# A change to a kernel

A Trainium2 kernel in Tile for eight cores. Each change is traced through the code before it is run; then its result is given, and at the end why.

## The inputs

From the reference program:

~~~python
kernel_name = 'mk_seq_preln_d1_jaxref_r8_300691'
~~~

The reference program's inputs, by name, type and shape, before any split over the cores:

~~~text
L0_attn_x: bfloat16 [16, 256, 128]
L0_attn_W_qkv: bfloat16 [128, 384]
L0_attn_ln_gamma: bfloat16 [8]
L0_attn_ln_beta: bfloat16 [8]
L0_attn_W_proj: bfloat16 [128, 128]
L0_attn_b_proj: bfloat16 [128]
L0_ffn_Wqkv: bfloat16 [6, 128, 3072]
L0_ffn_q_scale: bfloat16 [6, 64]
L0_ffn_k_scale: bfloat16 [6, 64]
L0_ffn_Wo: bfloat16 [6, 1024, 128]
L0_ffn_ln_g: bfloat16 [6, 128]
L0_ffn_ln_b: bfloat16 [6, 128]
L0_ffn_W1: bfloat16 [6, 128, 682]
L0_ffn_b1: bfloat16 [6, 682]
L0_ffn_W2: bfloat16 [6, 341, 128]
L0_ffn_b2: bfloat16 [6, 128]
~~~

## The kernel

This version passes the check below. Lines that stand in the diff are not repeated here, as marked.

~~~python
import math
import numpy as np
import concourse.tile as tile
from concourse import mybir
BF = mybir.dt.bfloat16
F32 = mybir.dt.float32
A = mybir.AluOpType
F = mybir.ActivationFunctionType
# ... lines 9 to 14 stand in the diff
def input_shard_spec():
    return {"L0_attn_x": (("core_a", "core_b", "hbm"), None, None)}
def _tables():
    half = np.arange(0, 64, 2, dtype=np.float64)
    inv_freq = 1.0 / 10000.0 ** (half / 64)
    t = np.arange(T, dtype=np.float64)
    ang = inv_freq[:, None] * t[None, :]
    base = (half + 0.4 * 64) / (1.4 * 64)
    power = (t - T // 2) / 16
    sc = base[:, None] ** power[None, :]
# ... lines 25 to 31 stand in the diff
    p = np.arange(128)
    ident = np.eye(128)
# ... lines 34 to 46 stand in the diff
    nxt = np.where(a[None, :] <= p[:, None] % 32, 0.0, -1e30)
    m = np.concatenate([own, nxt], 1)
    mask = np.tile(m[:, None, :], (1, 8, 1))
    mask[:, 7, 32:] = -1e30
# ... lines 51 to 58 stand in the diff
        o += v.shape[1]
    return np.concatenate([np.asarray(v, np.float32) for v in parts.values()], 1), off
def _npbf(x):
    import ml_dtypes
    return x.astype(ml_dtypes.bfloat16)
class K:
    def __init__(self, tc, ins, outs):
        self.tc, self.nc, self.ins, self.outs = tc, tc.nc, ins, outs
# ... lines 67 to 156 stand in the diff
        s0 = cp.tile([128, 32], F32, name="s0")
        nc.vector.tensor_reduce(s0[:], src, axis=mybir.AxisListType.X, op=A.add)
# ... lines 159 to 189 stand in the diff
                nc.gpsimd.tensor_tensor(
                    Ws[:, qk, :, h],
                    W[:, qk * 1024 : qk * 1024 + 1024].rearrange("p (g r h d) -> p g r h d", g=4, r=4, h=2)[:, :, :, h],
                    self.qsb[:, qk, l, h].unsqueeze(1).unsqueeze(1).broadcast_to((128, 4, 4, 32)), A.mult)
        b1 = self.lp.tile([128, 6], F32, name=n("b1e"), tag="b1e")
        pb = self.ps()
        for ag in range(2):
# ... lines 197 to 208 stand in the diff
                               reason="act table order")
    def act(self, out, in_, f, **kw):
        i = self.nc.scalar.activation(out, in_, f, **kw)
        if f in (F.Ln, F.Exp, F.Gelu):
            self.dep(i, self.tab)
            self.users.append(i)
        return i
    def table(self, name):
        i = self.nc.scalar.preload_act_table_set(name)
        for u in self.users:
            self.dep(i, u)
        if self.tab is not None:
            self.dep(i, self.tab)
        self.tab, self.users = i, []
    def ln(self, b, xb, out, g=None):
        nc = self.nc
        xc = self.ps()
        nc.tensor.matmul(xc[:, 0:T], self.c["cen"], xb, start=True, stop=True)
        sq = self.w(b, "lnsq", [T])
        self.act(sq[:], xc[:, 0:T], F.Square)
        va = self.ps()
        nc.tensor.matmul(va[:, 0:T], self.c["ones"], sq[:], start=True, stop=True)
        lg = self.w(b, "lnlg", [T], F32)
        self.act(lg[:], va[:, 0:T], F.Ln, bias=1e-5)
# ... lines 233 to 248 stand in the diff
        for t in range(2):
            nc.tensor.transpose(px[:, 128 * t : 128 * t + 128], self.xin[:, 2 * b + t, :], c["ident"])
        xT = self.w(b, "xT", [T], F32)
        nc.vector.tensor_copy(xT[:], px[:, 0:T])
# ... lines 253 to 259 stand in the diff
        qn = []
        for qk in range(2):
            pq = self.ps()
            nc.tensor.matmul(pq[:, 0:T], self.W0c[:, qk].rearrange("p h d -> p (h d)"), z[:], start=True, stop=True)
            sq = self.w(b, f"q0s{qk}", [T])
            self.act(sq[:], pq[:, 0:T], F.Square)
            pv = self.ps()
            nc.tensor.matmul(pv[:, 0:T], c["bd8"], sq[:], start=True, stop=True)
            lg = self.w(b, f"q0l{qk}", [T], F32)
            self.act(lg[:], pv[:, 0:T], F.Ln, bias=1e-5)
            rs = self.w(b, f"q0r{qk}", [T], F32)
            self.act(rs[:], lg[:], F.Exp, scale=-0.5)
            q = self.w(b, f"q0n{qk}", [T])
            nc.vector.scalar_tensor_tensor(q[:], pq[:, 0:T], gam, rs[:], A.mult, A.mult)
            qn.append(q)
        q = self.w(b, "q0f", [T])
        nc.vector.tensor_scalar(q[:], qn[0][:], bet, None, A.add)
        km = self.w(b, "k0m", [4, T])
        hmf = self.hmf
        for cc in range(4):
            nc.vector.tensor_scalar(km[:, cc], qn[1][:], bet, hmf[:, cc : cc + 1], A.add, A.mult)
        Vm = self.Vm[b]
        for w2 in range(2):
            pv = self.ps()
            nc.tensor.matmul(pv[:, 0:128], z[:, 128 * w2 : 128 * w2 + 128], self.W0[:, 256:384], start=True, stop=True)
            for cc in range(4):
                nc.scalar.activation(
                    Vm[:, w2, cc].rearrange("p (R k) -> p R k", R=4)[:, :, 8 * cc : 8 * cc + 8],
                    pv[:, 0:128].rearrange("p (R k) -> p R k", R=4)[:, :, 8 * cc : 8 * cc + 8], F.Copy)
        yield
        P = self.w(b, "P", [4, 4, 2, 64])
        S = [self.ps() for _ in range(4)]
        for cc in range(4):
            for w2 in range(2):
                for u in range(2):
                    for R in range(4):
                        t0 = 128 * w2 + 64 * u
                        nc.tensor.matmul(S[R][64 * u : 64 * u + 64, (cc * 2 + w2) * 64 : (cc * 2 + w2) * 64 + 64],
                                         km[32 * R : 32 * R + 32, cc, t0 : t0 + 64], q[32 * R : 32 * R + 32, t0 : t0 + 64],
                                         start=True, stop=True)
        for R in range(4):
            self.act(P[:, R].rearrange("p a b c -> p (a b c)"), S[R][:], F.Exp)
        yield
        O = [self.ps() for _ in range(2)]
        for od in range(2):
            for w2 in range(2):
                for cc in range(4):
                    for R in range(4):
                        for u in range(2):
                            col = od * 128 + w2 * 64
                            lh = Vm[64 * u : 64 * u + 64, w2, cc, 32 * R : 32 * R + 32] if od == 0 else \
                                c["onesc"][64 * u : 64 * u + 64, 32 * cc : 32 * cc + 32]
                            nc.tensor.matmul(O[u][32 * R : 32 * R + 32, col : col + 64], lh,
                                             P[64 * u : 64 * u + 64, R, cc, w2, :], start=cc == 0, stop=cc == 3)
        On = self.w(b, "O0n", [2, 2, 64])
        for u in range(2):
            lg = self.w(b, f"o0l{u}", [128], F32)
            self.act(lg[:], O[u][:, 128:256], F.Ln)
            rs = self.w(b, f"o0r{u}", [128], F32)
            self.act(rs[:], lg[:], F.Exp, scale=-1.0)
            nc.vector.tensor_tensor(On[:, :, u], O[u][:, 0:128].rearrange("p (w q) -> p w q", w=2),
                                    rs[:].rearrange("p (w q) -> p w q", w=2), A.mult)
        y = self.ps()
        nc.tensor.matmul(y[:, 0:T], self.Wp0[:], On[:].rearrange("p a b c -> p (a b c)"), start=True, stop=True)
        x1 = self.w(b, "x1", [T], F32)
        bp = self.vT[:, self.vi["bp"] : self.vi["bp"] + 1]
# ... lines 326 to 357 stand in the diff
            pv = self.ps()
            for wi in range(2):
                w = 2 * w2 + wi
                for r in range(4):
# ... lines 362 to 438 stand in the diff
                    nc.tensor.matmul(O[r][64 * cc : 64 * cc + 64, j * T + 32 * w : j * T + 32 * w + n],
# ... lines 440 to 495 stand in the diff
        with tc.sbuf_pool(name="cp", bufs=1) as self.cp, tc.sbuf_pool(name="lp", bufs=2) as self.lp, \
                tc.sbuf_pool(name="wp", bufs=1) as self.wp, tc.psum_pool(name="pp", bufs=4) as self.pp:
# ... lines 498 to 515 stand in the diff
                            next(s[b])
# ... lines 517 to 529 stand in the diff
~~~

## The check

Each version is built for the chip and then run in the instruction-level simulator with its race detector on. The run must end, and the outputs must be finite and agree with the reference within bounds. A version can fail by a data race, a semaphore race, a deadlock, NaN or inf, wrong values, a read of memory that it has not written, or a refusal by the build. The simulator fills memory that was never written with NaN and refuses most reads of bytes that still belong to an earlier tile. Tile gives a tile its slot at its first write; tiles of one tag take their slots in the order in which the code first writes them, while other ready work may be reordered; a deadlock over slots is found when the kernel is built.

## Change 1, to the kernel above

~~~diff
--- before.py
+++ after.py
@@ -9,6 +9,7 @@
 LNEXP = "natural_log_exp_and_others"
 GELU = "gelu_and_others"
 DEPTH = 6
+OFFSET = 6
 T = 256
 DI = 341
 CH = ((0, 128), (128, 128), (256, 85))
@@ -25,7 +26,7 @@
     c = np.cos(ang)
     tn = np.sin(ang) / c
     perm = np.arange(T).reshape(2, 4, 32).transpose(0, 2, 1).reshape(-1)
-    ctab = np.stack([c * sc, (c / sc)[:, perm]], 1)
+    ctab = np.stack([c * sc, (c / sc)[:, perm]], 1) * 1024.0
     ctab = np.tile(ctab, (4, 1, 1)).reshape(128, 2 * T)
     tk = tn[:, perm]
     ttab = np.tile(np.stack([tn, -tn, tk, -tk], 1), (4, 1, 1)).reshape(128, 4 * T)
@@ -34,13 +35,12 @@
     cen = np.eye(128) - 1.0 / 128
     ones = np.full((128, 128), 1.0 / 128)
     bd8 = (p[:, None] // 8 == p[None, :] // 8) / 8.0
-    cen8 = np.eye(128) - bd8
     j = np.arange(32)
-    oneh = np.stack([(j[None, :] == qk * 4 + p[:, None] // 32) * 1.0 for qk in range(2)], 1).reshape(128, 64)
-    selb = np.concatenate([(p[:, None] % 32 == qk * 4 + p[None, :] // 32) * 1.0 for qk in range(2)], 1)
+    oneh = (j[None, :] % 4 == p[:, None] // 32) * 1.0
+    selb = np.concatenate([(p[:, None] == 32 * g + p[None, :] // 32) * 1.0 for g in range(4)], 1)
     seld = (p[:, None] // 32 == j[None, :] % 4) * 1.0
     selr = np.concatenate(
-        [((p[:, None] % 32 == r) & ((p[:, None] // 32) % 2 == p[None, :] // 64)) * 1.0 for r in range(4)], 1
+        [(p[:, None] == 64 * (p[None, :] // 64) + 32 * jj + r) * 1.0 for r in range(4) for jj in range(2)], 1
     )
     a = np.arange(32)
     own = np.where(a[None, :] >= p[:, None] % 32, 0.0, -1e30)
@@ -51,8 +51,8 @@
     mask = mask.reshape(128, 512)
     hm = np.stack([((p // 8) % 4 == cc) * 1.0 for cc in range(4)], 1)
     onesc = np.stack([np.tile(((np.arange(32) // 8) == cc) * 1.0, (128, 1)) for cc in range(4)], 1).reshape(128, 128)
-    parts = dict(ident=ident, cen=cen, ones=ones, bd8=bd8, cen8=cen8, oneh=oneh, selb=selb, seld=seld, selr=selr,
-                 mask=mask, hm=hm, onesc=onesc, ctab=ctab, ttab=ttab)
+    parts = dict(ident=ident, cen=cen, ones=ones, bd8=bd8, hm=hm, onesc=onesc, oneh=oneh, selb=selb, seld=seld, selr=selr,
+                 mask=mask, ctab=ctab, ttab=ttab)
     off, o = {}, 0
     for k, v in parts.items():
         off[k] = (o, v.shape[1])
@@ -67,90 +67,65 @@
     def ps(self, shape=(128, 512), dt=F32, tag="ps"):
         self.n = getattr(self, "n", 0) + 1
         return self.pp.tile(list(shape), dt, name=f"ps{self.n}", tag=tag)
-    SHARE = dict(sq="sv", v="sv", rb="rC", On="kr", q0l0="fa", q0l1="fa", q0r0="fb", q0r1="fb", lnlg="fa", lnrs="fb",
-                 sm="fa", dlg="fa", o0l0="fa", o0l1="fa", o0r0="fb", o0r1="fb", lnsq="ba", q0s0="ba", q0s1="ba",
-                 q0n0="bb", q0n1="bb", xb="bc", z="bd", x1b="bc", q0f="bd2", xs="xs", xn="bc", O0n="bd", xo="bc")
+    SHARE = dict(q0l0="fa", q0l1="fa", q0r0="fb", q0r1="fb", lnlg="fa", lnrs="fb", lk="fa", lq="fa", dlg="fa",
+                 o0l0="fa", o0l1="fa", o0r0="fb", o0r1="fb", lnsq="ba", q0s0="ba", q0s1="ba", q0n0="bb", q0n1="bb",
+                 xb="bc", z="bd", x1b="bc", q0f="bd2", xn="bc", O0n="bd", xo="bc", xn0="fb", vk="v", vq="v",
+                 P="sqk", rb="sqq")
+    TWO = ("fa", "fb", "ba", "bb", "bc", "xs", "xf", "v")
     def w(self, b, name, shape, dt=BF):
         self.n = getattr(self, "n", 0) + 1
         tag = self.SHARE.get(name, name)
         return self.wp.tile([128] + list(shape), dt, name=f"{name}_{b}_{self.n}", tag=f"{tag}_{b}",
-                            bufs=2 if tag in ("fa", "fb", "ba", "bb", "xs", "xf") else 1)
+                            bufs=2 if tag in self.TWO else 1)
+    def hp(self, n=200):
+        return self.tc.high_priority(offset=n)
     def setup(self):
         nc, ins = self.nc, self.ins
         cp = self.cp
         tab, off = _tables()
         dt = nc.inline_tensor(_npbf(tab), name="ctables")
         x = ins["L0_attn_x"]
+        g = nc.gpsimd
         self.xin = cp.tile([128, 4, 128], BF, name="xin")
         nc.sync.dma_start(out=self.xin[:], in_=x[:, :, :].rearrange("b (t p) c -> p (b t) c", p=128))
         ct = cp.tile([128, tab.shape[1]], BF, name="ct")
         a0 = off["oneh"][0]
         nc.sync.dma_start(out=ct[:, 0:a0], in_=dt[:, 0:a0])
         self.W0 = cp.tile([128, 384], BF, name="W0")
-        nc.sync.dma_start(out=self.W0[:], in_=ins["L0_attn_W_qkv"][:, :])
-        nc.sync.dma_start(out=ct[:, a0:], in_=dt[:, a0:])
+        nc.scalar.dma_start(out=self.W0[:], in_=ins["L0_attn_W_qkv"][:, :])
+        self.Wp0 = cp.tile([128, 128], BF, name="Wp0")
+        nc.scalar.dma_start(out=self.Wp0[:], in_=ins["L0_attn_W_proj"][:, :])
         self.c = {k: ct[:, o : o + n] for k, (o, n) in off.items()}
-        self.Wp0 = cp.tile([128, 128], BF, name="Wp0")
-        nc.sync.dma_start(out=self.Wp0[:], in_=ins["L0_attn_W_proj"][:, :])
+        self.tabs = (ct, dt, a0)
         vec = cp.tile([96, 128], BF, name="vec")
         nc.vector.memset(vec[:], 0.0)
         self.vi = {}
-        g = nc.gpsimd
         r = 0
+        for nm, key in (("gam", "L0_attn_ln_gamma"), ("bet", "L0_attn_ln_beta")):
+            self.vi[nm] = r
+            g.dma_start(out=vec[r : r + 1, :].rearrange("o (h d) -> o h d", d=8),
+                        in_=ins[key][:].unsqueeze(0).unsqueeze(0).broadcast_to((1, 16, 8)))
+            r += 1
         def put(name, n, src, cols=(0, 128)):
             nonlocal r
             self.vi[name] = r
             g.dma_start(out=vec[r : r + n, cols[0] : cols[1]], in_=src)
             r += n
         put("bp", 1, ins["L0_attn_b_proj"][:].unsqueeze(0))
-        for nm, key in (("gam", "L0_attn_ln_gamma"), ("bet", "L0_attn_ln_beta")):
-            self.vi[nm] = r
-            g.dma_start(out=vec[r : r + 1, :].rearrange("o (h d) -> o h d", d=8),
-                        in_=ins[key][:].unsqueeze(0).unsqueeze(0).broadcast_to((1, 16, 8)))
-            r += 1
+        self.vi["qs"] = r
+        for qk, key in enumerate(("L0_ffn_q_scale", "L0_ffn_k_scale")):
+            g.dma_start(out=vec[r : r + 12, :].rearrange("a (q p) -> a q p", q=4),
+                        in_=ins[key][:, :].rearrange("l (h p) -> (l h) p", h=2).unsqueeze(1).broadcast_to((12, 4, 32)))
+            r += 12
+        qsb = cp.tile([128, 2, 6, 64], BF, name="qsb")
+        for qk, key in enumerate(("L0_ffn_q_scale", "L0_ffn_k_scale")):
+            g.dma_start(out=qsb[:, qk], in_=ins[key][:, :].unsqueeze(0).broadcast_to((128, 6, 64)))
         put("lng", 6, ins["L0_ffn_ln_g"][:, :])
         put("lnb", 6, ins["L0_ffn_ln_b"][:, :])
-        put("b2", 6, ins["L0_ffn_b2"][:, :])
         for ag in range(2):
             for c, (o, n) in enumerate(CH):
                 put(f"b1_{ag}{c}", 6, ins["L0_ffn_b1"][:, ag * DI + o : ag * DI + o + n], (0, n))
-        self.vi["qs"] = r
-        for qk, key in enumerate(("L0_ffn_q_scale", "L0_ffn_k_scale")):
-            for rr in range(4):
-                g.dma_start(out=vec[r : r + 12, 32 * rr : 32 * rr + 32],
-                            in_=ins[key][:, :].rearrange("l (h p) -> (l h) p", h=2))
-            r += 12
-        nv = r
-        qsb = cp.tile([128, 2, 6, 64], BF, name="qsb")
-        for qk, key in enumerate(("L0_ffn_q_scale", "L0_ffn_k_scale")):
-            g.dma_start(out=qsb[:, qk], in_=ins[key][:, :].unsqueeze(0).broadcast_to((128, 6, 64)))
-        pv = self.ps()
-        nc.tensor.matmul(pv[:, 0:nv], vec[0:nv, :], self.c["ident"][0:nv, 0:nv], start=True, stop=True)
-        self.vT = cp.tile([128, nv], F32, name="vT")
-        nc.vector.tensor_copy(self.vT[:], pv[:, 0:nv])
-        self.vTb = cp.tile([128, nv], BF, name="vTb")
-        nc.vector.tensor_copy(self.vTb[:], pv[:, 0:nv])
-        q0 = self.vi["qs"]
-        qv = cp.tile([128, 24], F32, name="qv")
-        t1 = cp.tile([128, 24], F32, name="t1")
-        nc.vector.tensor_tensor(t1[:], self.vT[:, q0 : q0 + 24], self.vT[:, q0 : q0 + 24], A.mult)
-        nc.vector.tensor_scalar(t1[:], t1[:], 1e-24, 2e-12, A.is_lt, A.mult)
-        nc.vector.tensor_tensor(qv[:], self.vT[:, q0 : q0 + 24], t1[:], A.add)
-        nc.vector.tensor_tensor(qv[:], qv[:], qv[:], A.mult)
-        inv = cp.tile([128, 24], F32, name="inv")
-        nc.vector.reciprocal(inv[:], qv[:])
-        self.wsel = cp.tile([128, 2, 12, 32], BF, name="wsel")
-        for qk in range(2):
-            nc.vector.tensor_tensor(
-                self.wsel[:, qk],
-                self.c["oneh"][:, qk * 32 : qk * 32 + 32].unsqueeze(1).broadcast_to((128, 12, 32)),
-                inv[:, qk * 12 : qk * 12 + 12].unsqueeze(2).broadcast_to((128, 12, 32)), A.mult)
-        t2 = cp.tile([128, 768], F32, name="t2")
-        qf = qsb[:].rearrange("p a b c -> p (a b c)")
-        nc.vector.tensor_tensor(t2[:], qf, qf, A.mult)
-        nc.vector.tensor_scalar(t2[:], t2[:], 1e-24, 2e-12, A.is_lt, A.mult)
-        self.qsb = cp.tile([128, 2, 6, 2, 32], BF, name="qsbc")
-        nc.vector.tensor_tensor(self.qsb[:].rearrange("p a b c d -> p (a b c d)"), qf, t2[:], A.add)
+        self.vec, self.nv, self.qraw = vec, r, qsb
         W0c = cp.tile([128, 2, 16, 8], BF, name="W0c")
         self.W0c = W0c
         src = self.W0[:, 0:256].rearrange("p (h d) -> p h d", d=8)
@@ -159,31 +134,77 @@
         nc.vector.tensor_scalar(s0[:], s0[:], 0.125, None, A.mult)
         nc.vector.tensor_tensor(W0c[:].rearrange("p a h d -> p (a h) d"), src,
                                 s0[:].unsqueeze(2).broadcast_to((128, 32, 8)), A.subtract)
-        self.kbd, self.Vm = [], []
+        self.hmf = cp.tile([128, 4], F32, name="hmf")
+        nc.vector.tensor_copy(self.hmf[:], self.c["hm"])
+        self.kbd, self.Vm, self.On, self.hh, self.acc = [], [], [], [], []
         for b in range(2):
             vm = cp.tile([128, 2, 4, 128], BF, name=f"Vm{b}")
-            nc.gpsimd.memset(vm[:], 0.0)
+            g.memset(vm[:].rearrange("p a b c -> p (a b c)").bitcast(F32), 0.0)
             self.Vm.append(vm)
         for b in range(2):
             kb = cp.tile([128, 4, 2, 2, 4, 128], BF, name=f"kbd{b}")
-            nc.gpsimd.memset(kb[:], 0.0)
+            (nc.vector if b == 0 else g).memset(kb[:].rearrange("p a b c d e -> p (a b c d e)").bitcast(F32), 0.0)
             self.kbd.append(kb)
+            on = cp.tile([128, 4, 2, 258], BF, name=f"On{b}")
+            g.memset(on[:, :, :, ::257], 0.0)
+            self.On.append(on)
+            hh = cp.tile([128, 3, 258], BF, name=f"hh{b}")
+            g.memset(hh[:], 0.0)
+            g.memset(hh[64:96, 2, 1:257], 1.0)
+            self.hh.append(hh)
         self.L = {}
+    def setup2(self):
+        nc, cp = self.nc, self.cp
+        nv = self.nv
+        ct, dt, a0 = self.tabs
+        nc.sync.dma_start(out=ct[:, a0:], in_=dt[:, a0:])
+        pv = self.ps()
+        nc.tensor.matmul(pv[:, 0:nv], self.vec[0:nv, :], self.c["ident"][0:nv, 0:nv], start=True, stop=True)
+        self.vT = cp.tile([128, nv], F32, name="vT")
+        nc.vector.tensor_copy(self.vT[:], pv[:, 0:nv])
+        self.vTb = cp.tile([128, nv], BF, name="vTb")
+        nc.vector.tensor_copy(self.vTb[:], pv[:, 0:nv])
+    def setup3(self):
+        nc, cp = self.nc, self.cp
+        q0 = self.vi["qs"]
+        qv = cp.tile([128, 24], F32, name="qv")
+        t1 = cp.tile([128, 24], F32, name="t1")
+        nc.vector.tensor_tensor(t1[:], self.vT[:, q0 : q0 + 24], self.vT[:, q0 : q0 + 24], A.mult)
+        nc.vector.tensor_scalar(t1[:], t1[:], 1e-24, 2e-12, A.is_lt, A.mult)
+        nc.vector.tensor_tensor(qv[:], self.vT[:, q0 : q0 + 24], t1[:], A.add)
+        nc.vector.scalar_tensor_tensor(qv[:], qv[:], 2.0**-20, qv[:], A.mult, A.mult)
+        inv = cp.tile([128, 24], F32, name="inv")
+        nc.vector.reciprocal(inv[:], qv[:])
+        self.wsel = cp.tile([128, 24, 32], BF, name="wsel")
+        nc.vector.tensor_tensor(self.wsel[:], self.c["oneh"].unsqueeze(1).broadcast_to((128, 24, 32)),
+                                inv[:].unsqueeze(2).broadcast_to((128, 24, 32)), A.mult)
+        t2 = cp.tile([128, 768], F32, name="t2")
+        qf = self.qraw[:].rearrange("p a b c -> p (a b c)")
+        nc.gpsimd.tensor_tensor(t2[:], qf, qf, A.mult)
+        nc.gpsimd.tensor_scalar(t2[:], t2[:], 1e-24, 2e-12, A.is_lt, A.mult)
+        self.qsb = cp.tile([128, 2, 6, 2, 32], BF, name="qsbc")
+        nc.gpsimd.tensor_tensor(self.qsb[:].rearrange("p a b c d -> p (a b c d)"), qf, t2[:], A.add)
     def load_layer(self, l):
         nc, ins = self.nc, self.ins
         n = lambda s: f"{s}{l}"
         W = self.lp.tile([128, 3072], BF, name=n("W"), tag="W")
         nc.sync.dma_start(out=W[:], in_=ins["L0_ffn_Wqkv"][l, :, :])
         Wo = self.lp.tile([128, 4, 2, 128], BF, name=n("Wo"), tag="Wo")
-        src = ins["L0_ffn_Wo"][l, :, :].rearrange("(j c r d) n -> c r j d n", j=2, c=2, r=4, d=64)
+        src = ins["L0_ffn_Wo"][l, :, :].rearrange("(c jr d) n -> c d jr n", c=2, jr=8, d=64)
         for c in range(2):
-            for r in range(4):
-                nc.sync.dma_start(out=Wo[64 * c : 64 * c + 64, r], in_=src[c, r].rearrange("j d n -> d j n"))
+            nc.sync.dma_start(out=Wo[64 * c : 64 * c + 64].rearrange("p r j n -> p (r j) n"), in_=src[c])
         W1 = self.lp.tile([128, 2 * DI], BF, name=n("W1"), tag="W1")
         nc.sync.dma_start(out=W1[:], in_=ins["L0_ffn_W1"][l, :, :])
         W2 = self.lp.tile([128, 3, 128], BF, name=n("W2"), tag="W2")
-        for c, (o, k) in enumerate(CH):
-            nc.sync.dma_start(out=W2[0:k, c], in_=ins["L0_ffn_W2"][l, o : o + k, :])
+        nc.sync.dma_start(out=W2[:, 0:2], in_=ins["L0_ffn_W2"][l, 0:256, :].rearrange("(c p) n -> p c n", c=2))
+        nc.sync.dma_start(out=W2[0:85, 2], in_=ins["L0_ffn_W2"][l, 256:341, :])
+        nc.sync.dma_start(out=W2[85:86, 2], in_=ins["L0_ffn_b2"][l : l + 1, :])
+        self.L[l] = dict(W=W, Wo=Wo, W1=W1, W2=W2)
+    def prep_layer(self, l):
+        nc = self.nc
+        n = lambda s: f"{s}{l}"
+        L = self.L[l]
+        W, W1 = L["W"], L["W1"]
         Ws = self.lp.tile([128, 2, 4, 2, 4, 32], BF, name=n("Ws"), tag="Ws")
         for qk in (1, 0):
             for h in range(2):
@@ -197,12 +218,13 @@
             for c, (o, k) in enumerate(CH):
                 nc.tensor.matmul(pb[0:k, ag * 3 + c : ag * 3 + c + 1], W1[:, ag * DI + o : ag * DI + o + k],
                                  self.vTb[:, self.vi["lnb"] + l : self.vi["lnb"] + l + 1], start=True, stop=True)
-        for ag in range(2):
-            for c, (o, k) in enumerate(CH):
-                vi = self.vi[f"b1_{ag}{c}"] + l
-                nc.vector.tensor_tensor(b1[0:k, ag * 3 + c : ag * 3 + c + 1], pb[0:k, ag * 3 + c : ag * 3 + c + 1],
-                                        self.vT[0:k, vi : vi + 1], A.add)
-        self.L[l] = dict(W=W, Wo=Wo, W1=W1, W2=W2, Ws=Ws, b1=b1)
+        vi = self.vi["b1_00"] + l
+        bv = b1[:].rearrange("p (a c) -> p a c", a=2)
+        pbv = pb[:, 0:6].rearrange("p (a c) -> p a c", a=2)
+        vv = self.vT[:, vi : vi + 31 : 6].rearrange("p (a c) -> p a c", a=2)
+        nc.vector.tensor_tensor(bv[:, :, 0:2], pbv[:, :, 0:2], vv[:, :, 0:2], A.add)
+        nc.vector.tensor_tensor(bv[0:85, :, 2], pbv[0:85, :, 2], vv[0:85, :, 2], A.add)
+        L["Ws"], L["b1"] = Ws, b1
     def dep(self, a, b):
         self.tc.add_manual_dep(a.ins, b.ins.name,
                                mybir.DependencyInfo(mybir.DependencyClass.NoSync, mybir.DependencyReason.DATA),
@@ -233,16 +255,9 @@
         rs = self.w(b, "lnrs", [T], F32)
         self.act(rs[:], lg[:], F.Exp, scale=-0.5)
         if g is None:
-            nc.vector.tensor_tensor(out, xc[:, 0:T], rs[:], A.mult)
+            out(xc[:, 0:T], rs[:])
         else:
             nc.vector.scalar_tensor_tensor(out, xc[:, 0:T], g, rs[:], A.mult, A.mult)
-    def shift(self, b, xf):
-        xs = self.w(b, "xs", [T])
-        nc = self.nc
-        nc.vector.tensor_copy(xs[0:64, :], xf[0:64, :])
-        nc.vector.tensor_copy(xs[64:128, 1:T], xf[64:128, 0 : T - 1])
-        nc.vector.memset(xs[64:128, 0:1], 0.0)
-        return xs
     def attn0(self, b):
         nc, c = self.nc, self.c
         px = self.ps(dt=BF, shape=(128, 1024))
@@ -253,7 +268,7 @@
         xb = self.w(b, "xb", [T])
         nc.vector.tensor_copy(xb[:], px[:, 0:T])
         z = self.w(b, "z", [T])
-        self.ln(b, xb[:], z[:])
+        self.ln(b, xb[:], lambda xc, rs: nc.vector.tensor_tensor(z[:], xc, rs, A.mult))
         yield
         gam = self.vT[:, self.vi["gam"] : self.vi["gam"] + 1]
         bet = self.vT[:, self.vi["bet"] : self.vi["bet"] + 1]
@@ -326,32 +341,84 @@
         nc.vector.scalar_tensor_tensor(x1[:], y[:, 0:T], bp, xT[:], A.add, A.add)
         x1b = self.w(b, "x1b", [T])
         nc.vector.scalar_tensor_tensor(x1b[:], y[:, 0:T], bp, xT[:], A.add, A.add)
-        xf = self.w(b, "xf", [T], F32)
-        self.ln(b, x1b[:], xf[:])
-        self.x1[b], self.xf[b] = x1, xf
+        yield
+        xf = self.w(b, "xf", [T + 1], F32)
+        xs = self.w(b, "xs", [T + 1])
+        nc.gpsimd.memset(xf[0:64, T : T + 1], 0.0)
+        nc.gpsimd.memset(xf[64:128, 0:1], 0.0)
+        def skew(xc, rs):
+            nc.vector.tensor_tensor(xf[0:64, 0:T], xc[0:64, :], rs[0:64, :], A.mult)
+            nc.vector.tensor_tensor(xf[64:128, 1 : T + 1], xc[64:128, :], rs[64:128, :], A.mult)
+            nc.vector.tensor_copy(xs[:], xf[:])
+        self.ln(b, x1b[:], skew)
+        self.x1[b], self.xf[b], self.xs[b] = x1, xf, xs
         yield
     def layer(self, b, l):
         nc, c = self.nc, self.c
         L = self.L[l]
-        xs = self.shift(b, self.xf[b])
-        xp = xs[:].rearrange("p (v w a) -> p v a w", v=2, w=4)
-        raw = self.w(b, "raw", [4, 2, 2, T])
-        sq = self.w(b, "sq", [4, 2, 2, T])
-        for g in range(4):
-            for qk in (1, 0):
+        xs = self.xs[b]
+        x0 = xs[:, 0:T]
+        xp = x0.rearrange("p (v w a) -> p v a w", v=2, w=4)
+        raw = [self.w(b, "rawq", [4, 2, T]), self.w(b, "rawk", [4, 2, T])]
+        sq = [self.w(b, "sqq", [4, 2, T]), self.w(b, "sqk", [4, 2, T])]
+        rC = [self.w(b, "rCq", [4, T]), self.w(b, "rCk", [4, T])]
+        rot = [self.w(b, "qr", [4, 2, T]), self.w(b, "kr", [4, 2, T])]
+        def rawp(qk):
+            for g in range(4):
                 pq = self.ps()
                 for h in range(2):
                     o = pq[:, h * T : h * T + T]
                     nc.tensor.matmul(o if qk == 0 else o.rearrange("p (v a w) -> p v a w", v=2, w=4),
-                                     L["Ws"][:, qk, g, h].rearrange("p r d -> p (r d)"), xs[:] if qk == 0 else xp,
+                                     L["Ws"][:, qk, g, h].rearrange("p r d -> p (r d)"), x0 if qk == 0 else xp,
                                      start=True, stop=True)
-                self.act(raw[:, g, qk].rearrange("p h t -> p (h t)"), pq[:], F.Copy)
-            r2 = raw[:, g].rearrange("p a h t -> p (a h t)")
-            s2 = sq[:, g].rearrange("p a h t -> p (a h t)")
-            if g % 2 == 0:
-                nc.gpsimd.tensor_tensor(s2, r2, r2, A.mult)
+                self.act(raw[qk][:, g].rearrange("p h t -> p (h t)"), pq[:], F.Copy)
+                eng = nc.vector if qk == 1 else nc.gpsimd
+                r2 = raw[qk][:, g].rearrange("p h t -> p (h t)")
+                eng.tensor_tensor(sq[qk][:, g].rearrange("p h t -> p (h t)"), r2, r2, A.mult)
+        def rmsp(qk):
+            ss = self.ps()
+            for h in range(2):
+                for g in range(4):
+                    nc.tensor.matmul(ss[32 * g : 32 * g + 32, 0:T], self.wsel[:, qk * 12 + 2 * l + h], sq[qk][:, g, h],
+                                     start=h == 0, stop=h == 1)
+            lg = self.w(b, "lk" if qk else "lq", [T], F32)
+            rr = self.w(b, "rk" if qk else "rq", [T])
+            with self.hp():
+                self.act(lg[:], ss[:, 0:T], F.Ln, bias=1e-30)
+                self.act(rr[:], lg[:], F.Exp, scale=-0.5)
+            for g2 in range(2):
+                pr = self.ps()
+                for gi in range(2):
+                    g = 2 * g2 + gi
+                    nc.tensor.matmul(pr[:, gi * T : gi * T + T], c["selb"][:, 128 * g : 128 * g + 128], rr[:],
+                                     start=True, stop=True)
+                nc.vector.scalar_tensor_tensor(
+                    rC[qk][:, 2 * g2 : 2 * g2 + 2], pr[:].rearrange("p (g t) -> p g t", g=2), 1e12 / 1024,
+                    c["ctab"][:, qk * T : qk * T + T].unsqueeze(1).broadcast_to((128, 2, T)), A.min, A.mult)
+        def rotp(qk, G):
+            gs = slice(2 * G, 2 * G + 2)
+            u = raw[qk]
+            v = self.w(b, "vk" if qk else "vq", [2, 2, T])
+            nc.vector.tensor_tensor(u[:, gs], raw[qk][:, gs], rC[qk][:, gs].unsqueeze(2).broadcast_to((128, 2, 2, T)), A.mult)
+            tt = c["ttab"][:, 2 * T * qk : 2 * T * qk + 2 * T].rearrange("p (h t) -> p h t", h=2)
+            nc.vector.tensor_tensor(v[:, :, ::-1], u[:, gs], tt.unsqueeze(1).broadcast_to((128, 2, 2, T)), A.mult)
+            eng = nc.gpsimd if (qk == 0 and G == 1) else nc.vector
+            if eng is nc.gpsimd:
+                for g in range(2):
+                    eng.tensor_tensor(rot[qk][:, 2 * G + g], u[:, 2 * G + g], v[:, g], A.add)
             else:
-                nc.vector.tensor_tensor(s2, r2, r2, A.mult)
+                eng.tensor_tensor(rot[qk][:, gs], u[:, gs], v[:], A.add)
+            if qk == 1:
+                for r in range(4):
+                    nc.sync.dma_start(
+                        out=self.kbd[b][32 * r : 32 * r + 32, gs, :, :, r].rearrange("p g h w t -> p (g h w) t"),
+                        in_=rot[1][32 * r : 32 * r + 32, gs].rearrange("p g h (w t) -> p (g h w) t", w=2))
+        rawp(1)
+        yield
+        rawp(0)
+        yield
+        rmsp(1)
+        yield
         V = self.w(b, "V", [8, 4, 64])
         Wv = L["W"][:, 2048:3072].rearrange("p (g r d) -> p r g d", g=4, r=4)
         for w2 in range(4):
@@ -362,77 +429,52 @@
                     nc.tensor.matmul(pv[32 * r : 32 * r + 32, wi * 256 : wi * 256 + 256].rearrange("p (g d) -> p g d", g=4),
                                      xs[:, 32 * w : 32 * w + 32], Wv[:, r], start=True, stop=True)
             self.act(V[:, 2 * w2 : 2 * w2 + 2].rearrange("p w g d -> p (w g d)"), pv[:], F.Copy)
-        yield
-        ss = self.ps()
-        for i, (qk, h) in enumerate(((0, 0), (0, 1), (1, 0), (1, 1))):
-            for g in range(4):
-                nc.tensor.matmul(ss[32 * g : 32 * g + 32, 0:T], self.wsel[:, qk, 2 * l + h], sq[:, g, qk, h],
-                                 start=i == 0, stop=i == 3)
-        sm = self.w(b, "sm", [T], F32)
-        nc.vector.tensor_scalar(sm[:], ss[:, 0:T], 1e-24, None, A.max)
-        self.act(sm[:], sm[:], F.Ln, scale=2.0**20)
-        rr = self.w(b, "rr", [T])
-        self.act(rr[:], sm[:], F.Exp, scale=-0.5, bias=self.bias10[:, 0:1])
-        rC = self.w(b, "rC", [4, 2, T])
+        rotp(1, 0)
+        yield
+        rotp(1, 1)
+        rmsp(0)
+        yield
+        rotp(0, 0)
+        yield
+        rotp(0, 1)
+        yield
+        q = rot[0]
+        P = self.w(b, "P", [4, 8, 64])
+        dn = self.ps()
         for g in range(4):
-            pr = self.ps()
-            for qk in range(2):
-                nc.tensor.matmul(pr[:, qk * T : qk * T + T], c["selb"][32 * g : 32 * g + 32, 128 * qk : 128 * qk + 128],
-                                 rr[32 * g : 32 * g + 32, :], start=True, stop=True)
-            nc.vector.tensor_tensor(rC[:, g].rearrange("p a t -> p (a t)"), pr[:], c["ctab"], A.mult)
-        yield
-        u = raw
-        v = self.w(b, "v", [4, 2, 2, T])
-        qk_t = [self.w(b, "qr", [4, 2, T]), self.w(b, "kr", [4, 2, T])]
-        kbd = self.kbd[b]
-        for qk in (1, 0):
-            nc.vector.tensor_tensor(u[:, :, qk], raw[:, :, qk], rC[:, :, qk].unsqueeze(2).broadcast_to((128, 4, 2, T)), A.mult)
-            tt = c["ttab"][:, 2 * T * qk : 2 * T * qk + 2 * T].rearrange("p (h t) -> p h t", h=2).unsqueeze(1).broadcast_to((128, 4, 2, T))
-            nc.vector.tensor_tensor(v[:, :, qk, ::-1], u[:, :, qk], tt, A.mult)
-            eng = nc.vector
-            eng.tensor_tensor(qk_t[qk][:], u[:, :, qk], v[:, :, qk], A.add)
-            if qk == 1:
-                for r in range(4):
-                    nc.sync.dma_start(out=kbd[32 * r : 32 * r + 32, :, :, :, r].rearrange("p g h w t -> p (g h w) t"),
-                                      in_=qk_t[1][32 * r : 32 * r + 32].rearrange("p g h (w t) -> p (g h w) t", w=2))
-        yield
-        q = qk_t[0]
-        P = self.w(b, "P", [4, 8, 64])
-        for g in range(4):
-            S = self.ps()
+            S = self.ps(tag="po")
             nc.tensor.matmul(S[:], c["ident"], c["mask"], start=True, stop=False, skip_group_check=True)
             for w in range(8):
                 n = 64 if w < 7 else 32
                 for h in range(2):
-                    nc.tensor.matmul(S[:, 64 * w : 64 * w + n], kbd[:, g, h, w // 4].rearrange("p r (a w) -> p (r a) w", w=4)[:, :, w % 4],
+                    nc.tensor.matmul(S[:, 64 * w : 64 * w + n],
+                                     self.kbd[b][:, g, h, w // 4].rearrange("p r (a w) -> p (r a) w", w=4)[:, :, w % 4],
                                      q[:, g, h, 32 * w : 32 * w + n], start=False, stop=(w == 7 and h == 1),
                                      skip_group_check=True)
             self.act(P[:, g].rearrange("p w t -> p (w t)"), S[:], F.Exp, scale=8.0)
-        yield
-        dn = self.ps()
-        for g in range(4):
             nc.tensor.matmul(dn[32 * g : 32 * g + 32, 0:T], c["seld"], P[:, g, :, 0:32], start=True, stop=False,
                              skip_group_check=True)
-        for g in range(4):
             nc.tensor.matmul(dn[32 * g : 32 * g + 32, 32:T], c["seld"], P[:, g, 0:7, 32:64], start=False, stop=True,
                              skip_group_check=True)
+            if g == 1:
+                yield
         lg = self.w(b, "dlg", [T], F32)
-        self.act(lg[:], dn[:, 0:T], F.Ln)
         rec = self.w(b, "rec", [T])
-        self.act(rec[:], lg[:], F.Exp, scale=-1.0)
+        with self.hp():
+            self.act(lg[:], dn[:, 0:T], F.Ln)
+            self.act(rec[:], lg[:], F.Exp, scale=-1.0)
+        yield
         rb = self.w(b, "rb", [4, 2, T])
-        for j in range(2):
-            for r2 in range(2):
-                pr = self.ps()
-                for ri in range(2):
-                    r = 2 * r2 + ri
-                    nc.tensor.matmul(pr[:, ri * T : ri * T + T], c["selr"][64 * j : 64 * j + 64, 128 * r : 128 * r + 128],
-                                     rec[64 * j : 64 * j + 64, :], start=True, stop=True)
-                self.act(rb[:, 2 * r2 : 2 * r2 + 2, j], pr[:].rearrange("p (r t) -> p r t", r=2), F.Copy)
-        On = self.w(b, "On", [4, 2, T])
+        for r in range(4):
+            pr = self.ps()
+            for j in range(2):
+                nc.tensor.matmul(pr[:, j * T : j * T + T], c["selr"][:, 128 * (2 * r + j) : 128 * (2 * r + j) + 128],
+                                 rec[:], start=True, stop=True)
+            self.act(rb[:, r], pr[:].rearrange("p (j t) -> p j t", j=2), F.Copy)
+        On = self.On[b]
         O = [self.ps(tag="po") for _ in range(4)]
         for g in range(4):
-            cc, j = g % 2, g // 2
+            cc, j = g // 2, g % 2
             for w in range(8):
                 n = 64 if w < 7 else 32
                 for r in range(4):
@@ -440,56 +482,85 @@
                                      V[32 * r : 32 * r + 32, w, g, :], P[32 * r : 32 * r + 32, g, w, 0:n],
                                      start=w == 0, stop=w == 7, skip_group_check=True)
         for r in range(4):
-            nc.vector.tensor_tensor(On[:, r].rearrange("p j t -> p (j t)"), O[r][:], rb[:, r].rearrange("p j t -> p (j t)"),
-                                    A.mult)
+            nc.vector.tensor_tensor(On[:, r, :, 1 : T + 1], O[r][:].rearrange("p (j t) -> p j t", j=2), rb[:, r], A.mult)
         yield
         y = self.ps()
+        WoV = L["Wo"][:].rearrange("p r j n -> p (r j) n")
         for r in range(4):
             for j in range(2):
-                nc.tensor.matmul(y[:, 0:T], L["Wo"][:, r, j], On[:, r, j], start=(r == 0 and j == 0), stop=(r == 3 and j == 1))
-        xa = self.w(b, "xa", [T], F32)
-        nc.vector.tensor_tensor(xa[:], y[:, 0:T], self.xf[b][:], A.add)
-        xs2 = self.shift(b, xa)
+                for hf in range(2):
+                    nc.tensor.matmul(y[64 * hf : 64 * hf + 64, 0 : T + 1], WoV[:, j * 4 + r, 64 * hf : 64 * hf + 64],
+                                     On[:, r, j, 1 - hf : 258 - hf], start=(r == 0 and j == 0), stop=(r == 3 and j == 1))
+        xs2 = self.w(b, "xs", [T + 1])
+        xa = self.w(b, "xa", [T + 1], F32)
+        with self.hp():
+            nc.vector.tensor_tensor(xs2[:], y[:, 0 : T + 1], self.xf[b][:], A.add)
+        nc.vector.tensor_tensor(xa[:], y[:, 0 : T + 1], self.xf[b][:], A.add)
         xn = self.w(b, "xn", [T])
-        self.ln(b, xs2[:], xn[:], self.vT[:, self.vi["lng"] + l : self.vi["lng"] + l + 1])
+        with self.hp():
+            self.ln(b, xs2[:, 0:T], xn[:], self.vT[:, self.vi["lng"] + l : self.vi["lng"] + l + 1])
+        yield
         ge = self.w(b, "ge", [3, T])
-        hh = self.w(b, "hh", [3, T])
+        hh = self.hh[b]
         pf = []
-        for ci, (o, k) in enumerate(CH):
-            p = self.ps()
-            pf.append(p)
-            for ag in (1, 0):
-                nc.tensor.matmul(p[0:k, ag * T : ag * T + T], L["W1"][:, ag * DI + o : ag * DI + o + k], xn[:],
-                                 start=True, stop=True)
-        for ci, (o, k) in enumerate(CH):
-            if ci == 0:
-                self.table(GELU)
-            self.act(ge[0:k, ci], pf[ci][0:k, T : 2 * T], F.Gelu, bias=L["b1"][0:k, 3 + ci : 4 + ci])
-            nc.vector.scalar_tensor_tensor(hh[0:k, ci], pf[ci][0:k, 0:T], L["b1"][0:k, ci : ci + 1], ge[0:k, ci], A.add, A.mult)
-        self.table(LNEXP)
-        y2 = self.ps()
-        for ci, (o, k) in enumerate(CH):
-            nc.tensor.matmul(y2[:, 0:T], L["W2"][0:k, ci], hh[0:k, ci], start=ci == 0, stop=ci == 2)
-        xf = self.w(b, "xf", [T], F32)
-        vb = self.vi["b2"] + l
-        nc.vector.scalar_tensor_tensor(xf[:], y2[:, 0:T], self.vT[:, vb : vb + 1], xa[:], A.add, A.add)
-        self.xf[b] = xf
+        with self.hp():
+            for ci, (o, k) in enumerate(CH):
+                p = self.ps(tag="po")
+                pf.append(p)
+                for ag in (1, 0):
+                    nc.tensor.matmul(p[0:k, ag * T : ag * T + T], L["W1"][:, ag * DI + o : ag * DI + o + k], xn[:],
+                                     start=True, stop=True)
+            for ci, (o, k) in enumerate(CH):
+                if ci == 0:
+                    self.table(GELU)
+                self.act(ge[0:k, ci], pf[ci][0:k, T : 2 * T], F.Gelu, bias=L["b1"][0:k, 3 + ci : 4 + ci])
+                nc.vector.scalar_tensor_tensor(hh[0:k, ci, 1 : T + 1], pf[ci][0:k, 0:T], L["b1"][0:k, ci : ci + 1],
+                                               ge[0:k, ci], A.add, A.mult)
+            self.table(LNEXP)
+            y2 = self.ps()
+            for ci, (o, k) in enumerate(CH):
+                k2 = 86 if ci == 2 else k
+                for hf in range(2):
+                    nc.tensor.matmul(y2[64 * hf : 64 * hf + 64, 0 : T + 1], L["W2"][0:k2, ci, 64 * hf : 64 * hf + 64],
+                                     hh[0:k2, ci, 1 - hf : 258 - hf], start=ci == 0, stop=ci == 2)
+            xsn = self.w(b, "xs", [T + 1])
+            nc.vector.tensor_tensor(xsn[:], y2[:, 0 : T + 1], xa[:], A.add)
+        xf = self.w(b, "xf", [T + 1], F32)
+        nc.vector.tensor_tensor(xf[:], y2[:, 0 : T + 1], xa[:], A.add)
+        self.xf[b], self.xs[b] = xf, xsn
         yield
     def fin(self, b):
         nc = self.nc
         xo = self.w(b, "xo", [T])
-        nc.vector.tensor_tensor(xo[:], self.xf[b][:], self.x1[b][:], A.add)
+        xf, x1 = self.xf[b], self.x1[b]
+        nc.vector.tensor_tensor(xo[0:64, :], xf[0:64, 0:T], x1[0:64, :], A.add)
+        nc.vector.tensor_tensor(xo[64:128, :], xf[64:128, 1 : T + 1], x1[64:128, :], A.add)
         for t in range(2):
             pt = self.ps(dt=BF, shape=(128, 1024))
             nc.tensor.transpose(pt[:, 0:128], xo[:, t::2], self.c["ident"])
             nc.vector.tensor_copy(self.mine[:, b, t], pt[:, 0:128])
         yield
     def stream(self, b):
-        yield from self.attn0(b)
+        at = self.attn0(b)
+        next(at)
+        if b == 0:
+            self.setup2()
+            self.load_layer(0)
+        yield
+        yield from at
         for l in range(DEPTH):
-            if b == 0:
-                self.load_layer(l)
-            yield from self.layer(b, l)
+            if b == 0 and l == 0:
+                self.setup3()
+                self.prep_layer(0)
+            it = self.layer(b, l)
+            for i, _ in enumerate(it):
+                if b == 1 and l + 1 < DEPTH and i == 1:
+                    self.load_layer(l + 1)
+                if b == 0 and l + 1 < DEPTH and i == 9:
+                    if l + 1 not in self.L:
+                        self.load_layer(l + 1)
+                    self.prep_layer(l + 1)
+                yield
         yield from self.fin(b)
     def run(self):
         tc, nc = self.tc, self.nc
@@ -498,18 +569,14 @@
             self.mine = self.cp.tile([128, 2, 2, 128], BF, name="mine")
             self.tab, self.users = None, []
             self.table(LNEXP)
-            self.bias10 = self.cp.tile([128, 1], F32, name="bias10")
-            nc.vector.memset(self.bias10[:], 10.0 * math.log(2.0))
             self.setup()
-            self.hmf = self.cp.tile([128, 4], F32, name="hmf")
-            nc.vector.tensor_copy(self.hmf[:], self.c["hm"])
-            self.x1, self.xf = [None, None], [None, None]
+            self.x1, self.xf, self.xs = [None, None], [None, None], [None, None]
             s = [self.stream(0), self.stream(1)]
             done = [False, False]
             i = 0
             while not all(done):
                 for b in range(2):
-                    if b == 1 and i < 3:
+                    if b == 1 and i < OFFSET:
                         continue
                     if not done[b]:
                         try:
@@ -517,13 +584,13 @@
                         except StopIteration:
                             done[b] = True
                 i += 1
-            every = self.w(0, "v", [8, 512])
-            with tc.collective(replica_groups=[list(range(8))], shared_outs=[every[:]], sems=1) as cc:
+            every = self.kbd[0][:, 0:2].rearrange("p g h w r t -> p (g h w r t)").rearrange("p (r f) -> p r f", r=8)
+            with tc.collective(replica_groups=[list(range(8))], shared_outs=[every], sems=1) as cc:
                 (recv,) = cc.sems
-                cc.remote_dma_broadcast_einops(every[:], self.mine[:].rearrange("p b t c -> p (b t c)"), remote_sem=recv,
+                cc.remote_dma_broadcast_einops(every, self.mine[:].rearrange("p b t c -> p (b t c)"), remote_sem=recv,
                                                repeat="R p f -> S p R f")
-                cc.wait_inc(recv, 16, acquire=[every[:]])
+                cc.wait_inc(recv, 16, acquire=[every])
             nc.sync.dma_start(out=self.outs[0][:, :, :].rearrange("(r b) (p t) c -> p r b (t c)", b=2, t=2),
-                              in_=every[:].rearrange("p r (b f) -> p r b f", b=2))
+                              in_=every.rearrange("p r (b f) -> p r b f", b=2))
 def kernel(tc: tile.TileContext, ins: dict, outs: list) -> None:
     K(tc, ins, outs).run()
~~~

### Trace

**1. The hunks in order.**
- Constants: `OFFSET = 6`; `ctab` times 1024; `cen8` removed; `oneh`, `selb`, `selr` reshaped; `hm` and `onesc` moved ahead of `oneh`.
- Tags: `SHARE` and `TWO` change (P with sqk, rb with sqq, v with two slots); `hp` is new.
- `setup` is split into three parts. Persistent `On[b]` and `hh[b]` get 258 columns.
- `load_layer` and `prep_layer` are separated; b2 becomes row 85 of W2.
- `ln` takes a callback; `shift` is replaced by 257-column skewed `xf`, `xs`, `xa`.
- `layer` is cut into 12 stages; S and pf use PSUM tag "po".
- `fin` unskews; `stream` schedules loads; the collective target is `kbd[0]`.

**2. Are the table columns loaded before use?** `a0` is 4·128 + 4 + 128 = 644. The first DMA covers ident, cen, ones, bd8, hm and onesc. `hmf` reads hm and attn0 reads onesc, both inside it. The rest is loaded in `setup2`, emitted after stage 1 of stream 0; oneh is first read in `setup3`, later still. No printed line uses cen8; hidden lines are not judged.

**3. The vec rows.** gam 0, bet 1, bp 2, qs 3..26, lng 27..32, lnb 33..38, b1 39..74, so nv = 75, within 96. `vT[:, vi : vi + 31 : 6]` at l = 0 gives 39, 45, .., 69; at l = 5 it gives 44..74, and the stop of 75 is legal. Unfilled parts of the 85-wide rows hold the memset zero. The add reads c = 0,1 on 128 rows and c = 2 on 85 rows, exactly what the matmuls wrote. vT is first read at attn0 stage 2, after `setup2`.

**4. Is the norm scaling consistent?** `inv` is 2^20/q², so ss is 2^20 s and rr is 2^-10 s^-1/2. The clamp at `1e12 / 1024` followed by ctab·1024 restores the old value. With s = 0, ln(1e-30) gives rr near 1e15, finite. For q at the 2e-12 floor, inv is about 2.6e29, inside fp32 and bf16. The literal bias 1e-30 takes the same form as the 1e-5 literal; the ScalarE page allows an immediate bias.

**5. Selector matrices.** `oneh` puts group r's sum on every row 32g + j with j%4 = r. `selb` for g picks row 32g + r for output group r: right. All 32 rows per quadrant are written, so the K = 128 product meets no NaN. `selr` block 2r+jj picks row 64c + 32jj + r, that is g = 2c + jj; O uses `cc, j = g // 2, g % 2`, which agrees. Wo now holds head 8c + 4j + r at row block c, index 4j + r; `WoV[:, j * 4 + r]` reads that.

**6. Skew, by columns.** hf = 0 reads On columns 1..257 and hf = 1 reads 0..256, so y's upper half is delayed by one. Columns 0 and 257 come from `on[:, :, :, ::257]` and are never overwritten, since the writes are `1 : T + 1`. xf has zeros at (lower, 256) and (upper, 0). xs2[:,0:T] is therefore the old shift of xa. The MLP uses the same form: hh edges are zero, so b2 does not leak into the padding. `fin` takes the upper half from 1..256. Each hf has its own pair of quadrants, so per the PSUM page the two accumulation groups do not clear each other's bits; 257 fp32 fits a bank.

**7. Does row 85 of hh stay one?** The memset to 1.0 starts at partition 64, covering 64..95. The gated product writes `0:k` with k = 85, rows 0..84. Row 85 survives every layer. W2 row 85 is loaded and `k2 = 86` reads no further. The full zero memset comes earlier on the same tile and Tile orders the two.

**8. Rotary and kbd.** raw is multiplied in place element for element. `v[:, :, ::-1]` puts u[h]·tt[h] into 1-h, as before. The kbd slice has strides 2048, 1024, 512 for g, h, w, so it merges. Each call writes two g; both precede the S loop. Off-diagonal zeros come from the memset of 8192 bf16 seen as 4096 fp32, an even count.

**9. PSUM slots.** ps and po have four slots each, eight banks. dn lives from layer stage 8 into 9. Layer stage j of stream 0 runs at i = 4+j, so dn lives over i = 12..13. Stream 1's attn0 stage needing four S tiles runs at i = 8. At i = 12 it runs `rawp(0)`, one ps at a time. In the middle, stream 1's dn spans i = 18..19 against stages 2..3 of stream 0's layer 1, which need at most three. po takes four O tiles at stage 10 beside stage 4 of the other stream, and three pf tiles at 12 beside 6. No cycle appears.

**10. SBUF tags.** sqk is read by rmsp(1) before P is written; P's readers end at stage 10, before the next sqk. xs has two slots: xs, xs2, xsn; the third needs the first layer reads (rawp, V) finished, all earlier. xf likewise; xa has one slot. Table switches link earlier Ln and Exp users only, so `hp` cannot invert them.

**11. Layer weights.** Stream 1 loads l+1 at i = 12+12l; stream 0 preps it at 14+12l. At l = 0 that is 12 and 14, at l = 4 it is 60 and 62. The slot replaced held l-1, whose uses by both streams precede in code.

**12. Space, in bytes per partition.** cp: kbd 32768, ct 8608, On 8256, Vm 4096, hh 3136, t2 3072, the rest about 9376, sum 69312. lp: 14464·2 = 28928. wp per stream: raw, sq, qr, kr 24576, rC 4096, V 4096, v 4096, fa and fb 4096, ba, bb, bc 3072, bd, bd2 1024, xs 1088, xf 2112, xa 1056, x1 and xT 2048, km 2048, ge 1536, rk, rq, rec 1536, sum 56480, twice 112960. The total is 211200, against about 208 KiB: it fits with about 1,600 spare, little enough to leave some doubt.

**13. Engine rules.** GpSimd touches raw, sq, t2, rot, xf, hh and On, among others, all SBUF. Every DVE pair of SBUF inputs starts in one quadrant (the 64 halves match in skew and fin). Each DVE op has at most one PSUM tensor. The new Scalar-queue loads are same-type copies like the Sync ones they replace.

**14. Collective into kbd[0].** The view is 2·2·2·4·128 = 4096 = 8·512 elements. A peer could write while this core still reads kbd[0] in layer 5; `shared_outs=[every]` names the bytes it would write, so Tile's ready signal follows the last local S matmul that reads them. `acquire=[every]` orders the output DMA after arrival.

**15. Weighing.** No fault was followed to a failure. The riskiest new access is the peers' write into kbd[0], closed by `shared_outs=[every]`; next come the narrow space margin and the 1e-30 literal. The forecast is a pass.

Verdict before the run: it passes the check (chance of passing: 77 in 100).

### Result

The version passed the check.

## Why change 1 passed

A near version read memory that it had not written, or went out of bounds:

~~~text
concourse.bass_interp.WorkerFailure: Worker process crashed during simulation: 1 (exit code 1), 2 (exit code 1), 3 (exit code 1), 4 (exit code 1), 5 (exit code 1), 6 (exit code 1), 7 (exit code 1), 8 (exit code 1)
Worker 1 raised RuntimeError: Attempt to read data for psum tensor ps49_497 (id: 20) accessed memory that's potentially conflicting with
- ps33_313 (line 69, id: 16)
(The other workers' errors are in this exception's `raised`, and on stderr.)
~~~

From that version to this one:

~~~diff
--- before.py
+++ after.py
@@ -220,5 +220,9 @@
                                  self.vTb[:, self.vi["lnb"] + l : self.vi["lnb"] + l + 1], start=True, stop=True)
         vi = self.vi["b1_00"] + l
-        nc.vector.tensor_tensor(b1[:], pb[:, 0:6], self.vT[:, vi : vi + 31 : 6], A.add)
+        bv = b1[:].rearrange("p (a c) -> p a c", a=2)
+        pbv = pb[:, 0:6].rearrange("p (a c) -> p a c", a=2)
+        vv = self.vT[:, vi : vi + 31 : 6].rearrange("p (a c) -> p a c", a=2)
+        nc.vector.tensor_tensor(bv[:, :, 0:2], pbv[:, :, 0:2], vv[:, :, 0:2], A.add)
+        nc.vector.tensor_tensor(bv[0:85, :, 2], pbv[0:85, :, 2], vv[0:85, :, 2], A.add)
         L["Ws"], L["b1"] = Ws, b1
     def dep(self, a, b):
~~~

The easiest place to break was the bias sum in `prep_layer`. The bias matmuls write `pb[0:k, ag * 3 + c : ag * 3 + c + 1]`, and for c = 2 `CH` gives k = 85. Columns 2 and 5 of `pb` on rows 85 to 127 are therefore written by nothing.

The near version added `pb[:, 0:6]` in one instruction over all 128 rows and so read those words. They still belonged to an earlier tile of tag "ps": the message has a read of `ps49_497` conflicting with `ps33_313`. It prints no line for the read, but the names can be counted over `ps` and `w`: `ps49` is `pb` of the first `prep_layer`, and `ps33` is `O[1]` of attn0, four "ps" tiles earlier with four slots to the tag. The differing lines tie the read to this add.

This version adds `bv[:, :, 0:2]` on 128 rows, where k is 128, and `bv[0:85, :, 2]` on the rows written. The view `a=2` puts columns 2 and 5 at c = 2 for a = 0 and 1. Later reads take `L["b1"][0:k, ...]`, so rows 85 to 127 of those columns are never read.

The rule, that most reads of bytes that still belong to an earlier tile are refused, comes from the stated check, and the message shows it for this read.

On a chip. No chip run of this version is shown, and a pass in the simulator leaves that open.

The trace in hindsight. Step 3 decided it: "c = 2 on 85 rows, exactly what the matmuls wrote".

Step 2 is right in "4·128 + 4 + 128 = 644": ident, cen, ones and bd8 make 512, hm 4, onesc 128: 644, so the sum holds. Step 10, "the third needs the first layer reads (rawp, V) finished", also recounts correctly with two slots.

Step 9 is right in "Stream 1's attn0 stage needing four S tiles runs at i = 8": attn0 now yields after z, after Vm, after P, after x1b and after xf; starting at i = 6, the S stage is its third, i = 8, so this holds too.

One detail is false: step 10, "Table switches link earlier Ln and Exp users only". `act` appends Gelu users to `self.users` as well, so the switch back to `LNEXP` is linked behind the Gelu activations; the conclusion that `hp` cannot invert the switches is unharmed.

The pass settles, for the checker only, the thin space margin of step 12, the `1e-30` bias and the reuse of `kbd[0]`.

To carry over. When per-column additions are merged into one wide instruction over a PSUM tile, compare the partitions it reads in each column with those each matmul wrote, especially for a short last chunk.
